# A change to a kernel

A Trainium2 kernel in raw Bass. Each change is traced through the code before it is run; then its result is given, and at the end why.

## The inputs

From the reference program:

~~~python
kernel_name = 'mk_gnn_preln_d4_gnn_r8_2a85a8'
~~~

The reference program's inputs, by name, type and shape:

~~~text
x: float32 [12500, 32]
src: int32 [212500]
dst: int32 [212500]
edge_type_16: int32 [212500]
edge_type_86: int32 [212500]
edge_weight: float32 [212500]
edge_weight1: float32 [212500, 1]
L0_gnn_weight: float32 [8, 32, 32]
L0_gnn_w_comp: float32 [16, 8]
L1_gnn_W: float32 [3, 32, 32]
L1_gnn_b: float32 [32]
L2_gnn_weight: float32 [16, 32, 32]
L2_gnn_w_comp: float32 [86, 16]
L2_gnn_self_loop_weight: float32 [32, 32]
L2_gnn_A1_w: float32 [32, 32]
L2_gnn_A1_b: float32 [32]
L2_gnn_A2_w: float32 [32, 32]
L2_gnn_A2_b: float32 [32]
L2_gnn_rel_emb: float32 [86, 32]
~~~

## The kernel

This version passes the check below. Parts that the changes do not touch are left out, as marked.

~~~python
from contextlib import ExitStack
import numpy as np
import concourse.bass as bass
from concourse import mybir
from concourse.alu_op_type import AluOpType as ALU
F32 = mybir.dt.float32
I32 = mybir.dt.int32
BF16 = mybir.dt.bfloat16
ACT = mybir.ActivationFunctionType
X_AXIS = mybir.AxisListType.X
XY_AXES = mybir.AxisListType.XY
P = 128
N = 12500
E = 212500
D = 32
# ... lines 16 to 29 left out
PG = {s: n * SBG for s, n in BLOCKS.items()}
# ... lines 31 to 33 left out
W2 = 256
FIELDS = 5
SPLIT = 3 * D
# ... lines 37 to 43 left out
UNIT = {s: SLOTS // len(h) for s, h in HIDDEN.items()}
TURNS = {s: n // UNIT[s] for s, n in BLOCKS.items()}
# ... lines 46 to 52 left out
assert NPAD % BUCKET == 0 and sum(n for _, n in BATCHES) == NBK and NSB % 2 == 0 and SORTS * BODY <= NG
# ... lines 54 to 68 left out
SW = NPAD + W2
# ... lines 70 to 93 left out
def gnn_kernel(nc, x, src, dst, et16, et86, ew, ew1, w0, comp0, w1, b1, w2, comp2, selfw,
# ... lines 95 to 104 left out
    with ctx:
        def sb(name, shape, dt=F32):
            return ctx.enter_context(nc.sbuf_tensor(name, shape, dt))
        def sem(name):
            return ctx.enter_context(nc.semaphore(name))
# ... lines 110 to 161 left out
        half_tiles = sb("half_tiles", [P, 2 * BT * SPLIT], BF16)
# ... lines 163 to 165 left out
        row_splits = [r.rearrange("p (t c) -> p t c", c=SPLIT) for r in row_splits]
# ... lines 167 to 173 left out
        to_oh = {s: [onehot_piece(s, 2 + j).rearrange("p (k w) -> p k w", w=W2) for j in range(2)] for s in BLOCKS}
        row_stage = [[tbuf[:, h, a * PIECES[0][1] * ROW2:(a + 1) * PIECES[0][1] * ROW2].rearrange("p (r c) -> p r c", c=ROW2)
                      for h in range(2)] for a in range(2)]
        slot_rows = [m[:, 640:976].bitcast(BF16).rearrange("p (k c) -> p k c", c=SPLIT) for m in (mem_a, mem_b)]
# ... lines 178 to 190 left out
        over_cap, over_far = small[13:15]
        ew_here = small[15]
        low_col = sb("low_col", [P, NBK], BF16)
        low_row = sb("low_row", [NBK, CAP], BF16)
        overdone = sb("overdone", [P, 1])
        stat = sb("stat", [P, 3, 4, BT])
        hst = sb("hst", [P, P])
        ht = sb("ht", [P, P])
        sums_t = sb("sums_t", [P, 2 * P])
        t0buf = [flat[:, j * 4 * R0 * D:(j + 1) * 4 * R0 * D] for j in range(2)]
        hst4, ht4 = sums_t[:, 0:P], [mem_a[:, j * P:(j + 1) * P] for j in range(2)]
        ht2 = sums_t[0:2 * D, 0:P]
        tsq = sb("tsq", [P, 2 * D])
        tcent = sb("tcent", [P, 2 * D])
        tmean = sb("tmean", [P, 2])
        tdev = sb("tdev", [P, 2])
        iota_i = arena[:, 2752:2752 + P].bitcast(I32)
        iota = sb("iota", [P, P])
        pcol_i = sb("pcol_i", [P, 1], I32)
        pcol = sb("pcol", [P, 1])
        ident = sb("ident", [P, P])
        ones = sb("ones", [P, P])
        zero = sb("zero", [P, 1])
        iota2 = sb("iota2", [P, W2], BF16)
        pcol2 = sb("pcol2", [P, 2])
        ident_h = sb("ident_h", [P, P], BF16)
        ones_h = sb("ones_h", [P, P], BF16)
        not_before = sb("not_before", [P, P], BF16)
        unit3 = sb("unit3", [SPLIT, D])
        w0_s = mem_b[0:B0, :]
        comp0_s = sb("comp0_s", [B0, 2, 4, D])
        w0f = mem_a[:, 512:512 + R0 * D]
        w1_s = sb("w1_s", [D, 3, D])
        w021 = sb("w021", [2 * D, D])
        w12 = sb("w12", [P, D])
        b1_s = sb("b1_s", [1, D])
        w2_s = arena[0:B2, SLOTS * CH * NARROW:SLOTS * CH * NARROW + 1024].rearrange("p (i o) -> p i o", o=D)
        comp2_s = sb("comp2_s", [B2, R2])
        w2f = sb("w2f", [P, 2 * FIRST * len(PIECES), D + 1])
        rel_const = sb("rel_const", [P, 2 * FIRST * len(PIECES)])
        unit_self = sb("unit_self", [2 * D, D])
        a1 = sb("a1", [D, D + 1])
        a2 = sb("a2", [D, D + 1])
        a2a1 = sb("a2a1", [P, 2 * D + D + 1])
        y_const = sb("y_const", [1, 2 * D + D + 1])
        relt = sb("relt", [D, R2])
        drow_f = O[0:HG, 0:2 * GROUP].rearrange("p (h n) -> p h n", h=2)
        drow_i = drow_f.bitcast(I32)
        dst_i = big[:, 0:CH].bitcast(I32)
        edge_rows = [big[0:HG, 4096 + 2 * GROUP * j:4096 + 2 * GROUP * (j + 1)].rearrange("p (h n) -> p h n", h=2) for j in range(4)]
        src_r, et_r, ew1_r, ew_r = edge_rows
        dst_f = big[:, 2048:2048 + NG * CH]
        bounds_b = half_tiles[:, 0:2 * NG].bitcast(I32)
        next_i = half_tiles[:, 2 * NG:4 * NG].bitcast(I32)
        next_at = half_tiles[:, 2 * NG:4 * NG].bitcast(F32)
        ends = half_tiles[:, 4 * NG:4 * NG + NG * (CH - 1)].rearrange("p (g c) -> p g c", c=CH - 1)
        least = [arena[0:1, 2240 + 256 * j:2240 + 256 * j + NG + 1] for j in range(2)]
        least_i = least[1][:, 0:NG].bitcast(I32)
        mm_f = sb("mm_f", [HG, 2, 2])
        mm_i = sb("mm_i", [HG, 2], I32)
        mm_w = sb("mm_w", [HG, 2], I32)
        flag = sb("flag", [P, 1])
        mask = sb("mask", [P, NT])
        raw = sb("raw", [P, CH])
        att2 = sb("att2", [P, CH])
        node = sb("node", [P, 1])
        flag_i = sb("flag_i", [1, 1], I32)
        key, keyed = mem_b[:, :], mem_a[:, :]
        trow = tbuf[:, 0, 0:GROUP].bitcast(I32)
        base = sb("base", [P, 1])
        found = sb("found", [P, 2])
        last_e = own_u[:, 0:NT]
        target = sb("target", [P, CH], I32)
        got = sb("got", [P, CH])
        edge = sb("edge", [P, CH])
        ps_wide = ctx.enter_context(nc.psum_tensor("ps_wide", [P, 4, 512], F32))
        ps_agg = ctx.enter_context(nc.psum_tensor("ps_agg", [P, 512], F32))
        ps_t = ctx.enter_context(nc.psum_tensor("ps_t", [P, 512], F32))
        ps_z = ctx.enter_context(nc.psum_tensor("ps_z", [P, 512], F32))
        ps_h = ctx.enter_context(nc.psum_tensor("ps_h", [P, 512], F32))
        edge_turned = [t[:, 0:4 * HG].rearrange("p (c g) -> p c g", c=4) for t in (ps_agg, ps_t)]
# ... lines 272 to 277 stand in the diff
        turned = [t[:, 0:BT * 36].rearrange("p (t c) -> p t c", c=36) for t in (ps_t, ps_h)]
        wide = ps_wide[:, :, :].rearrange("p a b -> p (a b)")
        first_in_ps = ps_z[:, 0:WIN]
        att_p = ps_z[:, 128:128 + 2 * CH].rearrange("p (c a) -> p c a", a=2)
        last_in_ps = ps_z[:, 160:160 + CH]
        even = ps_t[:, 0:CH * D].rearrange("p (c d) -> p c d", d=D)
        odd_half = msg2[:, :, :, :].rearrange("p c a d -> p (c a d)")[:, 0:CH * D].rearrange("p (c d) -> p c d", d=D)
        y_own = [ps_wide[:, 2, 0:CH * (D + 1)].rearrange("p (c d) -> p c d", d=D + 1),
                 ps_h[:, 0:CH * (D + 1)].rearrange("p (c d) -> p c d", d=D + 1)]
        s_x = sem("x_loaded")
        s_src = sem("sources_and_types16_loaded")
        s_rowf = sem("edge_rows_as_floats")
        s_eturned = sem("edge_columns_turned")
        s_etaken = sem("edge_columns_copied")
        s_dst = sem("targets_loaded")
        s_next = sem("following_targets_loaded")
        s_ew = sem("both_weights_loaded")
        s_et86 = sem("types86_loaded")
        s_rows = sem("target_rows_loaded")
        s_wa = sem("first_layers_weights_loaded")
        s_wb = sem("later_layers_weights_loaded")
        s_pad = sem("padding_set")
        s_iota = sem("iota_made")
        s_const = sem("constants_made")
        s_mm = sem("group_bounds_made")
        s_meta_w = sem("group_bounds_written")
        s_meta_r = sem("group_bounds_read")
        s_idx = sem("row_numbers_known")
        s_w0p = sem("w0_product")
        s_w0c = sem("w0_copied")
        s_flagp = sem("unsorted_counts_ready")
        s_flag = sem("unsorted_flag_ready")
        s_lused = sem("target_row_used")
        s_lrow = sem("target_row_loaded")
        s_lstored = sem("last_edges_stored")
        s_lnext = sem("last_edges_group_wanted")
        s_ldst = sem("last_edges_targets_loaded")
        s_lgot = sem("last_edges_gathered")
        s_w2p = sem("w2_product")
        s_w2c = sem("w2_copied")
        s_out = sem("output_written")
        s_carry = sem("waits_carried")
        tile = [{n: sem(f"tile0_{n}") for n in ("h_ready", "h_staged", "h_turned", "ht_ready", "made", "copied")},
                {n: sem(f"tile1_{n}") for n in ("h_staged", "h_turned", "ht_ready", "made")}]
        tile.append({n: sem(f"tile2_{n}") for n in ("staged", "h_staged", "h_turned", "ht_ready", "made")})
        s_t0 = [sem("table0_stored_0"), sem("table0_stored_1")]
        s_t2 = [sem("table2_stored_0"), sem("table2_stored_1")]
        s_round = sem("table2_round_made")
        s_copied = sem("table2_products_copied")
        s_final = sem("tile_summed")
        s_z = sem("tile_z_product")
        blk = [{n: sem(f"block{e}_{n}") for n in names.split()} for e, names in enumerate(
            ("read u_ready u_stored", "u_ready u_stored", "u_ready u_stored", "read u_ready u_stored", "read u_ready"))]
        s_turned = sem("block_turned")
        s_cent = sem("block_centred")
        s_sq = sem("block_squared")
        s_var = sem("block_variance_ready")
        s_std = sem("block_deviation_ready")
        s_tvar = sem("tile_variance_ready")
        s_tstd = sem("tile_deviation_ready")
        s_oh = sem("sort_buckets_compared")
        s_rank = sem("sort_ranks_multiplied")
        s_sm = sem("sort_places_compared")
        s_weights = sem("sort_weights_by_bucket")
        s_placed = sem("sort_placed")
        s_lcolumn = sem("sort_low_numbers_ready")
        s_lturned = sem("sort_low_numbers_turned")
        s_lrowed = sem("sort_low_numbers_copied")
        s_lows = sem("sort_low_numbers_stored")
        s_odd = sem("irregular_counts_ready")
        s_odds = sem("irregular_counts_summed")
        s_irr = sem("irregular_flag_ready")
        s_xh = sem("rows_high_part")
        s_xr = sem("rows_less_high_part")
        s_xm = sem("rows_middle_part")
        s_xs = sem("rows_split")
        s_bc = [sem(f"low_numbers_spread_{j}") for j in range(RING)]
        s_from = sem("sources_compared")
        s_got = sem("slots_rows_picked")
        s_to = sem("targets_compared")
# ... lines 358 to 378 left out
        sums = [{n: sem(f"sum{s}_{n}") for n in (("onehot_ready", "sums_ready") if s == 3 else ())} for s in range(5)]
# ... lines 380 to 383 left out
        attn, more = [{n: sem(f"attention_{m}_{n}") for n in ("y_window", "turned", "laid_out", "y_own", "scores",
# ... lines 385 to 390 left out
        ROW0 = [0, 0, SPLIT, 0, 0]
# ... lines 392 to 471 left out
        def _(sp):
            def last_edges(to, a, done, n=E):
                at = (NG - 1) * GROUP
                full, rest = (n - at) // CH, (n - at) % CH
                sp.dma_start(to[0:full, :], a[at:at + full * CH].rearrange("(p c) -> p c", c=CH)).then_inc(done, 16)
                sp.dma_start(to[full:full + 1, 0:rest], a[at + full * CH:n].rearrange("(o c) -> o c", o=1)).then_inc(done, 16)
            def edge_array(to, a, done, n=E):
                c0 = (NG - 1) * CH
                sp.dma_start(to[:, 0:c0].rearrange("p (g c) -> p g c", c=CH),
                             a[0:(NG - 1) * GROUP].rearrange("(g p c) -> p g c", p=P, c=CH)).then_inc(done, 16)
                last_edges(to[:, c0:c0 + CH], a, done, n)
            def edge_lines(to, a, done):
                for h in range(2):
                    for r0, r1 in ((0, 96), (96, HG - h)):
                        sp.dma_start(to[r0:r1, h, :],
# ... lines 487 to 552 left out
            def store_nodes(e, to, of):
                view = nodes[to].rearrange("(t p) c -> p t c", p=P)
# ... lines 555 to 579 left out
        def _(pool):
# ... lines 581 to 641 left out
        def _(act):
# ... lines 643 to 668 left out
            def norm_blocks(n, width):
                for i in range(NB + 1):
                    if i < NB:
                        square(n, i)
                    if i > 0:
# ... lines 674 to 676 left out
                        if n == 3:
                            clear_turned(n, i - 1, SPLIT)
# ... lines 679 to 722 left out
            def pick_and_lay_out(s, h):
# ... lines 724 to 763 left out
                def pick_block(i, e):
                    for q, (b0, n) in enumerate(BATCHES):
# ... lines 766 to 769 left out
                        nc.scalar.copy(slot_rows[b][:, 0:n, :], picked_rows(b)[:, 0:n, 0:SPLIT]).then_inc(s_slot, 1)
# ... lines 771 to 854 left out
            def build_piece(t, h):
                r0, n = PIECES[h]
                if h == 0:
                    act.wait_ge(tile[2]["made"], t + 1)
                    act.wait_ge(blk[2]["u_ready"], t + 1)
                    carry_wait(act)
                    for a in range(2):
                        nc.scalar.copy(big[2 * D:2 * D + D + 1, bass.ds(t * (2 * P) + a * P, P)],
                                       ps_h[2 * D * a:2 * D * a + D + 1, P:2 * P])
                act.wait_ge(s_t2[h % 2], t * 64 + (16 if h < 2 else 48))
                carry_wait(act)
                for a in range(2):
                    nc.scalar.copy(row_stage[a][h % 2][:, 0:n, PAIR:PAIR + D],
                                   O[:, bass.ds(t * (2 * D) + a * D, D)].unsqueeze(1).to_broadcast([P, n, D]))
                for bank, a, g, at, r, m in piece_rounds(h):
                    act.wait_ge(s_round, t * BUILT + (4 * h + bank + 1))
                    nc.scalar.copy(row_stage[a][h % 2][:, at:at + m, 0:PAIR],
                                   made_banks[bank][:, 0:m * PAIR].rearrange("p (r c) -> p r c", c=PAIR)).then_inc(s_copied, 1)
                act.wait_ge(s_copied, t * BUILT + (4 * h + 5))
                for a in range(2):
                    view = table2[bass.ds(t * (2 * P * RP) + a * (P * RP), P * RP), :].rearrange("(p r) c -> p (r c)", p=P)
                    act.dma_start(view[:, r0 * ROW2:(r0 + n) * ROW2],
                                  row_stage[a][h % 2][:, 0:n, :].rearrange("p r c -> p (r c)")).then_inc(s_t2[h % 2], 16)
            def turn_own_rows():
                m = tile[1]
                for j in range(2 * NB):
                    act.wait_ge(m["h_turned"], 4 * BLOCKS[1] + j + 2)
                    nc.scalar.copy(big[SPLIT:P, j * HB * P:(j + 1) * HB * P], own_turned_to(j)).then_inc(m["ht_ready"], 1)
            def build_table0():
                m = tile[0]
                def stage(q):
                    nc.scalar.copy(hst4, H[:, q * P:(q + 1) * P]).then_inc(m["h_staged"], 1)
                def turn(q):
                    act.wait_ge(m["h_turned"], q + 1)
                    nc.scalar.copy(ht4[q % 2], ps_h[:, 0:P]).then_inc(m["ht_ready"], 1)
                stage(0)
                turn(0)
                stage(1)
                for q in range(QUADS):
                    if q + 1 < QUADS:
                        turn(q + 1)
                    if q + 2 < QUADS:
                        stage(q + 2)
                    if q > 1:
                        act.wait_ge(s_t0[q % 2], 16 * (q // 2))
                    for h in range(2):
                        act.wait_ge(m["made"], 4 * q + 2 * h + 2)
                        nc.scalar.copy(t0buf[q % 2][:, h * 1024:(h + 1) * 1024],
                                       wide[:, h * 1024:(h + 1) * 1024]).then_inc(m["copied"], 1)
            act.sem_inc(s_lrowed, 1)
            act.sem_inc(s_lows, 16)
            norm_blocks(0, 1)
            act.wait_ge(s_w0p, 1)
            nc.scalar.copy(w0f, ps_z[:, :]).then_inc(s_w0c, 1)
            act.wait_ge(tile[0]["h_ready"], 1)
            build_table0()
            act.wait_ge(s_idx, 1)
            lay_out_rows(0)
            act.wait_ge(s_irr, 1)
            irregular = act.value_load(irregular_i[0:1, 0:1], min_val=0, max_val=1)
            norm_blocks(1, 2)
            lay_out_first(1)
            split_rows(0, 0, lambda i: ubuf[0][i])
            pick_and_lay_out(1, 0)
            act.sem_inc(s_copied, 1)
            for h in range(2):
                act.sem_inc(s_t2[h], 16)
            lay_out_first(2)
            split_rows(1, 1, lambda i: ubuf[1][i], turn_own_rows)
            pick_and_lay_out(2, 1)
            act.wait_ge(s_idx, 2)
            attend()
            norm_blocks(3, 1)
            lay_out_first(4)
            split_rows(2, 3, lambda i: cols(H, i, D))
            pick_and_lay_out(4, 2)
        @block.tensor
        def _(pe):
            def add_rows(s, k, b, done):
                for c in range(CH):
# ... lines 935 to 940 stand in the diff
                g = turn_group(s, i, f, k)
                windows = bounds_of_group(pe, g)[1]
                pe.wait_ge(s_ready, (SUMMED[s] + f * SLOTS + k + 1) + i * SLOTS)
                add_rows(s, k, k % 2, s_summed)
                with pe.If(windows > 0):
                    with pe.Fori(0, windows) as w:
                        pe.reg_add(more_windows, more_windows, 1)
                        pe.wait_ge(s_more_ready, pe.snap(more_windows))
                        add_rows(s, k, k % 2, s_more_summed)
            def rank_edges(i):
                pe.wait_ge(s_oh, i + 1)
                for r in range(4):
                    at = slice(392 * r, 392 * (r + 1))
                    nc.tensor.matmul(ps_wide[:, r, 0:392], not_before[:, :], bucket_oh[:, at], start=True, stop=False)
                    last = nc.tensor.matmul(ps_wide[:, r, 0:392], ones_h[:, :], counted[:, at], start=False, stop=True)
                last.then_inc(s_rank, 1)
            def place_edges(i):
                pe.wait_ge(s_sm, i + 1)
                pe.wait_ge(s_weights, 3 * i + 3)
                carry_wait(pe)
                for j in range(SBC):
                    last = nc.tensor.matmul(ps_z[:, 0:FIELDS * NBK], place_oh[:, j, :], moved[:, j, :, :].rearrange("p f b -> p (f b)"),
                                            start=(j == 0), stop=(j == SBC - 1))
                last.then_inc(s_placed, 1)
            def turn_lows(i):
                pe.wait_ge(s_lcolumn, i + 1)
                pe.wait_ge(s_lrowed, i + 1)
                carry_wait(pe)
                nc.tensor.matmul(ps_h[0:NBK, 0:CAP], low_col[:, :], ident_h[:, :], start=True, stop=True).then_inc(s_lturned, 1)
            def later_products():
                pe.wait_ge(s_flagp, 1)
                nc.tensor.matmul(ps_z[0:1, 0:1], flag[:, :], ones[:, 0:1], start=True, stop=True)
                pe.wait_ge(s_wb, 16 * WB_DMAS)
                for r, o0 in enumerate(range(0, D, 5)):
                    if r >= 4:
                        pe.wait_ge(s_w2c, r - 3)
                    for o in range(o0, min(o0 + 5, D)):
                        last = nc.tensor.matmul(ps_wide[0:D, r % 4, (o - o0) * R2:(o - o0 + 1) * R2], w2_s[:, :, o],
                                                comp2_s[:, :], start=True, stop=True)
                    last.then_inc(s_w2p, 1)
                nc.tensor.matmul(ps_z[0:D + 1, 64:64 + R2], a1[:, :], relt[:, :], start=True, stop=True)
                nc.tensor.matmul(ps_z[0:D + 1, 192:192 + D + 1], a2[:, :], a1[:, :], start=True, stop=True).then_inc(s_w2p, 1)
            def sum_edges(s):
                if s == 0:
                    for a, b in SORT_PARTS:
                        with pe.Fori(a, b) as i:
                            for e in range(2):
                                rank_edges(2 * i + e)
                                for j in range(SORT):
                                    c, k = divmod(e * SORT + j, SLOTS)
                                    if j == SORT - 1:
                                        place_edges(2 * i + e)
                                    multiply_group(s, 3 * i + c, k)
                                turn_lows(2 * i + e)
                        if b == SETUP:
                            later_products()
                    with pe.Fori(3 * SORTS, STEPS) as i:
                        for k in range(SLOTS):
                            multiply_group(s, i, k)
                    pe.wait_ge(s_odd, 1)
                    nc.tensor.matmul(ps_z[:, 0:1], ones[:, :], overdone[:, :], start=True, stop=True).then_inc(s_odds, 1)
            def turn_own(t):
                pe.wait_ge(tile[1]["h_staged"], t + 1)
                carry_wait(pe)
                nc.tensor.transpose(ps_h[0:2 * D, 0:P], hst[:, 0:2 * D], ident[:, :]).then_inc(tile[1]["h_turned"], 1)
            def own_products(t):
                pe.wait_ge(tile[1]["ht_ready"], t + 1)
                carry_wait(pe)
                nc.tensor.matmul(ps_z[:, 0:D], ht2, w021[:, :], start=True, stop=False)
                nc.tensor.matmul(ps_z[:, 0:D], ones[0:1, :], b1_s[:, :], start=False, stop=True).then_inc(tile[1]["made"], 1)
            def pick_and_sum(s, h):
                if s == 2:
                    made, turned, built = [pe.alloc_register(f"pe_{n}") for n in ("made", "turned", "built")]
                    for r in (made, turned, built):
                        pe.reg_mov(r, 0)
                def pick(i, e, q, sums=False):
                    b0, n = BATCHES[q % NBATCH]
                    if s < 4 and (e > 0 or q > 1):
                        pe.wait_ge(s_wgh, ((BEFORE[h] + e) * NBATCH + q - 1) + i * NBATCH)
                        carry_wait(pe)
                    if sums:
                        next_pair(pe, i * TURN + e * TURN, made, sum_pair)
                    pe.wait_ge(s_from, ((BEFORE[h] + e) * NBATCH + q + RING + 1) + i * (UNIT[s] * NBATCH))
                    for k in range(n):
                        for a in range(2):
                            rows, by = rows_of(2 * (b0 + k) + a), from_oh[s][q % 2][:, a, k * CAP:(k + 1) * CAP]
                            if s == 2:
                                for j in range(3):
                                    last = nc.tensor.matmul(whole_rows(q % 2)[:, k, :], by, rows[:, j * D:(j + 1) * D],
                                                            start=(a == 0 and j == 0), stop=(a == 1 and j == 2))
                            else:
                                last = nc.tensor.matmul(picked_rows(q % 2)[:, k, 0:SPLIT], by, rows, start=(a == 0), stop=(a == 1))
                    last.then_inc(s_got, 1)
                def send(i, e, q):
                    b0, n = BATCHES[q]
                    if q == 0:
                        pe.wait_ge(s_sbadd, (BEFORE[h] + e + 1) + i * UNIT[s])
                        carry_wait(pe)
                    if s == 4:
                        pe.wait_ge(s_to, (e * NBATCH + q + 1) + i * (UNIT[s] * NBATCH))
                        carry_wait(pe)
                    pe.wait_ge(s_slot, ((BEFORE[h] + e) * NBATCH + q + 1) + i * (UNIT[s] * NBATCH))
                    for k in range(n):
                        last = nc.tensor.matmul(block_sums[s][0:SPLIT, 0:W2], slot_rows[q % 2][:, k, :], to_oh[s][q % 2][:, k, :],
                                                start=(b0 + k == 0), stop=(b0 + k == NBK - 1))
                    last.then_inc(s_sent, 1)
                def pick_weighed(i, f, first, last):
                    if first:
                        for q in range(3):
                            pick(i, f, q)
                    for q in range(NBATCH):
                        if s == 1:
                            t = 4 * i + (4 * f + q // 2)
                            own_products(t) if q % 2 else turn_own(t)
                        if s == 2 and not first:
                            next_piece(pe, (q - 3) % 4, turned, built, build_piece)
                        sums = s == 2 and q % 4 == 3 and (q >= 7 or not first)
                        if q + 3 < NBATCH or not last:
                            pick(i, f, q + 3, sums)
                        elif sums:
                            next_pair(pe, i * TURN + f * TURN, made, sum_pair)
                        if s == 2 and q % 4 == 2 and not first:
                            next_part(pe, made, turned, turn_pair)
                        if q in HIDDEN[s]:
                            multiply_group(s, i, HIDDEN[s][q], f)
                        send(i, f, q)
                    if s == 2 and last:
                        next_pieces(pe, range(1, 4), turned, built, build_piece)
                        next_part(pe, made, turned, turn_pair)
                        next_pair(pe, i * TURN + (f + 1) * TURN, made, sum_pair)
                        next_pieces(pe, range(4), turned, built, build_piece)
                        next_part(pe, made, turned, turn_pair)
                def pick_turn(i, f, last):
                    for e in range(UNIT[s]):
                        for q in range(NBATCH):
                            if q + 1 < NBATCH or e + 1 < UNIT[s] or not last:
                                pick(i, f * UNIT[s] + e, q + 1)
                            send(i, f * UNIT[s] + e, q)
                            if q in HIDDEN[s]:
                                multiply_group(s, i, e * len(HIDDEN[s]) + HIDDEN[s][q], f)
                pe.wait_ge(s_xs, (h + 1) * NB)
                if s == 2:
                    pe.wait_ge(tile[1]["ht_ready"], 4 * BLOCKS[1] + 2 * NB)
                if s == 4:
                    pick(0, 0, 0)
                    with pe.Fori(0, TURNS[s] - 1) as i:
                        pick_turn(i, 0, False)
                    pick_turn(0, TURNS[s] - 1, True)
                else:
                    pick_weighed(0, 0, True, False)
                    with pe.Fori(0, TURNS[s] - 2) as i:
                        pick_weighed(i, 1, False, False)
                    pick_weighed(0, TURNS[s] - 1, False, True)
                if TURNS[s] * SLOTS < GROUPS[s]:
                    with pe.Fori(TURNS[s], GROUPS[s] // SLOTS) as i:
                        for k in range(SLOTS):
                            multiply_group(s, i, k)
                with pe.If(irregular > 0):
                    for n, g in irregular_groups(pe, s):
                        windows = bounds_of_group(pe, g)[1]
                        pe.wait_ge(s_gready, (IRREGULAR[s] + 1) + n)
                        add_rows(s, 0, 0, s_gsummed)
                        with pe.If(windows > 0):
                            with pe.Fori(0, windows) as w:
                                pe.reg_add(more_windows, more_windows, 1)
                                pe.wait_ge(s_more_ready, pe.snap(more_windows))
                                add_rows(s, 0, 0, s_more_summed)
                if s == 2:
                    next_pieces(pe, range(4), turned, built, build_piece)
                    def norm_and_build(t):
                        sum_pair(t)
                        turn_pair(t)
                        for h4 in range(len(PIECES)):
                            build_piece(t, h4)
                    each_left_pair(pe, made, norm_and_build)
            def sum_pair(t):
                m = tile[2]
                pe.wait_ge(m["staged"], t + 1)
                for a in range(2):
                    last = nc.tensor.matmul(pair_sums[:, a * D:(a + 1) * D], sums_t[:, a * P:(a + 1) * P], w12[:, :], start=True, stop=True)
                last.then_inc(s_z, 1)
            def turn_pair(t):
                m = tile[2]
                pe.wait_ge(m["h_staged"], t + 1)
                nc.tensor.transpose(ps_h[:, 0:P], hst[:, :], ident[:, :]).then_inc(m["h_turned"], 1)
            def build_piece(t, h):
                m = tile[2]
                if h == 0:
                    pe.wait_ge(m["ht_ready"], t + 1)
                    carry_wait(pe)
                    y = ps_h[0:2 * D + D + 1, P:2 * P]
                    nc.tensor.matmul(y, a2a1[:, :], ht[:, :], start=True, stop=False)
                    nc.tensor.matmul(y, y_const[:, :], ones[0:1, :], start=False, stop=True).then_inc(m["made"], 1)
                pe.wait_ge(s_copied, t * BUILT + (4 * h + 1))
                carry_wait(pe)
                for bank, a, g, at, r, n in piece_rounds(h):
                    nc.tensor.matmul(made_banks[bank][:, 0:n * PAIR], ht[quarter(g), :],
                                     w2f[quarter(g), 2 * r:2 * (r + n), :].rearrange("p r c -> p (r c)"),
                                     start=True, stop=False)
                for bank, a, g, at, r, n in piece_rounds(h):
                    nc.tensor.matmul(made_banks[bank][:, 0:n * PAIR].rearrange("p (r c) -> p r c", c=D + 1)[:, :, D],
                                     ones[D * g:D * g + 1, :], rel_const[D * g:D * g + 1, 2 * r:2 * (r + n)],
                                     start=False, stop=True).then_inc(s_round, 1)
            def turn_own_rows():
                m = tile[1]
                for j in range(2 * NB):
                    pe.wait_ge(m["h_staged"], 4 * BLOCKS[1] + j // 2 + 1)
                    pe.wait_ge(m["ht_ready"], 4 * BLOCKS[1] + max(0, j - 1))
                    for k in range(HB):
                        t = j * HB + k
                        last = nc.tensor.transpose(own_turned_to(j)[:, k * P:(k + 1) * P], H[:, t * D:(t + 1) * D], ident[:, :])
                    last.then_inc(m["h_turned"], 1)
            def turn_onehots(rows):
                for c in range(CH):
                    nc.tensor.transpose(ps_wide[0:WIN, c // 4, (c % 4) * P:(c % 4 + 1) * P], rows[:, c, :], ident[:, :])
            def turn_y(done):
                nc.tensor.transpose(ps_wide[0:WIN, 3, 0:D + 1], ywin[:, :], ident[0:D + 1, 0:D + 1]).then_inc(done, 1)
            def pick_y(b, done):
                for c in range(CH):
                    last = nc.tensor.matmul(y_own[b][:, c, :], onehot_t[:, c, :], yw[:, :], start=True, stop=True)
                last.then_inc(done, 1)
            def add_messages(k, done):
                for c in range(CH):
                    last = nc.tensor.matmul(ps_agg[0:2 * D, 0:WIN], msg[:, c, :], onehots3[k][:, c, :],
                                            start=(c == 0), stop=(c == CH - 1))
                last.then_inc(done, 1)
            def attend():
                q = sums[3]
                count = pe.alloc_register("pe_more")
                pe.reg_mov(count, 0)
                pe.wait_ge(q["onehot_ready"], 1)
                turn_onehots(onehots3[0])
                pe.wait_ge(attn["y_window"], 1)
                turn_y(attn["turned"])
                pe.wait_ge(attn["laid_out"], 1)
                pick_y(0, attn["y_own"])
# ... lines 1177 to 1189 stand in the diff
                        with pe.If(windows > 0):
                            with pe.Fori(0, windows) as w:
                                pe.reg_add(count, count, 1)
                                n = pe.snap(count)
                                pe.wait_ge(more["onehot_ready"], n)
                                carry_wait(pe)
                                turn_onehots(onehots3[k])
                                pe.wait_ge(more["y_window"], n)
                                carry_wait(pe)
                                turn_y(more["turned"])
                                pe.wait_ge(more["laid_out"], n)
                                carry_wait(pe)
                                pick_y(b, more["y_own"])
                                pe.wait_ge(more["messages"], n)
                                add_messages(k, more["sums_ready"])
            def turn_blocks(e):
                s, c = blk[e], CHN[e]
                pe.wait_ge(s_added, ADDED[e])
                for i in range(NB):
                    if i > 1:
                        pe.wait_ge(s["u_ready" if e == 1 else "read"], i - 1)
                    for k in range(BT):
                        t = i * BT + k
                        to, at = turned[i % 2], slice(t * P, (t + 1) * P)
                        if e == 0:
                            last = nc.tensor.transpose(to[:, k, 0:c], big[0:c, at], ident[0:c, 0:c])
                        elif e == 3:
                            last = nc.tensor.matmul(to[:, k, 0:D], big[0:c, at], unit_self[:, :], start=True, stop=True)
                        else:
                            last = nc.tensor.matmul(to[:, k, 0:D], big[0:SPLIT, at], unit3[:, :], start=True, stop=True)
                    last.then_inc(s_turned, 1)
            pe.sem_inc(s_got, 2)
            pe.sem_inc(s_sent, 2)
            pe.sem_inc(tile[1]["h_turned"], 1)
            pe.sem_inc(tile[1]["made"], 1)
            pe.wait_ge(s_wa, 144)
            w0v = w0_s[:, :].rearrange("b (r a o) -> b a r o", a=2, o=D)
            for a in range(2):
                last = nc.tensor.matmul(ps_z[:, :].rearrange("p (r o) -> p r o", o=D),
                                        comp0_s[:, a, :, :].rearrange("b k i -> b (k i)"), w0v[:, a, :, :],
                                        start=(a == 0), stop=(a == 1))
            last.then_inc(s_w0p, 1)
            pe.wait_ge(s_const, 1)
            pe.wait_ge(s_w0c, 1)
            m = tile[0]
            def turn_quad(q):
                pe.wait_ge(m["h_staged"], q + 1)
                nc.tensor.transpose(ps_h[:, 0:P], hst4, ident[:, :]).then_inc(m["h_turned"], 1)
            def turn_edges(b):
                of, (h, c0) = b // 4, divmod(b % 4, 2)
                lines, n = (src_r, et_r, drow_f, ew1_r, ew_r)[of], HG - h
                if of < 3:
                    pe.wait_ge(s_rowf, of + 1)
                else:
                    pe.wait_ge(s_ew, 192)
                if b > 1:
                    pe.wait_ge(s_etaken, b - 1)
                for j in range(4):
                    last = nc.tensor.transpose(edge_turned[b % 2][:, j, 0:n],
                                               lines[0:n, h, :].rearrange("g (p c) -> g c p", c=CH)[:, 4 * c0 + j, :], ident[0:n, 0:n])
                last.then_inc(s_eturned, 1)
            turn_quad(0)
            for q in range(QUADS):
                if 0 < q <= 20:
                    turn_edges(q - 1)
                pe.wait_ge(m["ht_ready"], q + 1)
                if q + 1 < QUADS:
                    turn_quad(q + 1)
                for j in range(4):
                    if q > 0 and j % 2 == 0:
                        pe.wait_ge(m["copied"], 2 * q - 1 + j // 2)
                    at = slice(j * D, (j + 1) * D)
                    nc.tensor.matmul(ps_wide[:, j, :], ht4[q % 2][at, :], w0f[at, :], start=True, stop=True).then_inc(m["made"], 1)
            pe.wait_ge(s_meta_r, 32)
            sum_edges(0)
            pe.wait_ge(s_irr, 1)
            irregular = pe.value_load(irregular_i[0:1, 0:1], min_val=0, max_val=1)
            pe.wait_ge(s_lrowed, NSB + 1)
            turn_blocks(0)
            pick_and_sum(1, 0)
# ... lines 1270 to 1277 left out
        def _(dve):
# ... lines 1279 to 1340 left out
            def add_window(s, start):
                r0, r1 = ROW0[s], ROW0[s] + CHN[s]
                into = big[r0:r1, bass.ds(start, WIN)]
                V.tensor_tensor(into, into, ps_agg[r0:r1, 0:WIN], ALU.add)
# ... lines 1345 to 1396 left out
            def join_weights():
# ... lines 1398 to 1418 left out
                V.tensor_scalar(w12[SPLIT:P, :], w12[SPLIT:P, :], 2.0, None, ALU.mult)
# ... lines 1420 to 1474 left out
            def compare_places(i):
# ... lines 1476 to 1482 left out
                for j in range(SBC):
                    V.tensor_scalar(place_oh[:, j, :], iota2[:, 0:CAP], ranks[:, j:j + 1], None, ALU.is_equal)
# ... lines 1485 to 1497 left out
            def find_irregular():
                V.tensor_scalar(over_cap, most, float(CAP - 1), None, ALU.is_gt)
                V.tensor_scalar(over_far, furthest, float(W2), None, ALU.is_gt)
# ... lines 1501 to 1524 left out
            def pick_and_sum(s, h):
# ... lines 1526 to 1539 left out
                def compare_targets(i, e, q):
                    b0, n = BATCHES[q % NBATCH]
                    dve.wait_ge(s_sent, count(i, e, q, 1))
                    for k in range(n):
                        op = V.tensor_scalar(to_oh[s][q % 2][:, k, :], iota2[:, :], at_f[:, e % UNIT[s], b0 + k:b0 + k + 1], None, ALU.is_equal)
                    return op
                def add_block(i, e):
# ... lines 1547 to 1549 left out
                    into = (big[SPLIT:P, bass.ds(start, W2)] if s == 2 else big[0:SPLIT, bass.ds(start, W2)])
                    if s == 2:
                        for j in range(3):
                            op = V.tensor_tensor(into, into, ps_agg[j * D:(j + 1) * D, 0:W2], ALU.add)
                            if j < 2:
                                dve.drain()
                    else:
                        op = V.tensor_tensor(into, into, ps_t[0:SPLIT, 0:W2], ALU.add)
# ... lines 1558 to 1561 left out
                def pick_weighed(i, f, first, last):
# ... lines 1563 to 1568 left out
                    for q in range(NBATCH + ((8 if s == 2 else 4) if last else 0)):
# ... lines 1570 to 1577 left out
                        if q < NBATCH:
# ... lines 1579 to 1581 left out
                            if s == 1:
                                V.tensor_reduce(rows, picked_rows(b)[:, 0:n, 0:SPLIT].rearrange("p k (j d) -> p k d j", j=3), X_AXIS, ALU.add)
# ... lines 1584 to 1596 left out
                        if goes(q - 2):
                            n, b = BATCHES[(q - 2) % NBATCH][1], q % 2
                            dve.wait_ge(s_mid, count(i, f, q, -1))
                            V.tensor_tensor(slot_rows[b][:, 0:n, 2 * D:SPLIT], by_tile(rest[b][:, 0:n * D]),
# ... lines 1601 to 1727 left out
            def weigh(k, g, n, m):
# ... lines 1729 to 1743 left out
                for a, to in enumerate((even, odd_half)):
                    V.tensor_tensor(to, pairs[:, :, a, 0:D], att_p[:, :, a].unsqueeze(2).to_broadcast([P, CH, D]), ALU.mult)
# ... lines 1746 to 1753 left out
            def attend():
# ... lines 1755 to 1765 left out
                with dve.Fori(0, STEPS) as i:
                    for k in range(SLOTS):
# ... lines 1768 to 1775 left out
                        V.tensor_tensor(into, into, ps_agg[0:2 * D, 0:WIN], ALU.add)
                        with dve.If(windows > 0):
                            dve.reg_mov(at, start)
                            V.tensor_copy(cur[:, :], drel[:, bass.ds(g * CH, CH)])
                            with dve.Fori(0, windows) as w:
# ... lines 1781 to 1791 left out
                                V.tensor_tensor(into, into, ps_agg[0:2 * D, 0:WIN], ALU.add)
# ... lines 1793 to 1826 left out
            V.tensor_scalar(ident_h[:, :], iota[:, :], pcol[:, 0:1], None, ALU.is_equal)
            V.tensor_scalar(not_before[:, :], iota[:, :], pcol[:, 0:1], -1.0, ALU.is_le, ALU.mult)
            V.tensor_copy(iota2[:, 0:P], iota[:, :])
            V.tensor_scalar(iota2[:, P:W2], iota[:, :], float(P), None, ALU.add)
# ... lines 1831 to 1856 left out
            def take_edges(b, to):
# ... lines 1858 to 1860 left out
                V.tensor_copy(to.rearrange("p (g c) -> p c g", c=CH)[:, 4 * c0:4 * c0 + 4, h * HG:h * HG + n],
# ... lines 1862 to 1890 left out
            for h, first, to in ((0, 0, 0), (1, SECOND, HALVES * SBG)):
                n = (HALVES - first) * SBG
                V.tensor_copy(group_at[:, to:to + n].rearrange("p (i g) -> p i g", g=SBG),
# ... lines 1894 to 2047 left out
~~~

## The check

Each version is built for the chip and then run in the instruction-level simulator with its race detector on. The run must end, and the outputs must be finite and agree with the reference within bounds. A version can fail by a data race, a semaphore race, a deadlock, NaN or inf, wrong values, a read of memory that it has not written, or a refusal by the build. The simulator fills memory that was never written with NaN and refuses most reads of bytes that still belong to an earlier tile. The race detector takes semaphore waits and drains, with what follows from them, as order. Queue order serves between TensorE's matmuls and transposes, except in the row-tile case below; on another engine it does not order a compute instruction's write after an earlier compute instruction's read, whatever the distance. It also counts as data races, when nothing orders them, two engines on one PSUM bank and 32-partition quadrant, reads included; two matmuls from different row tiles of one tiling mode into one bank and quadrant; and two Pool instructions in which different Q7 cores both read or both write the same 16 partitions, the cores being counted from each operand's start partition. A wait on an engine's compute instruction covers its earlier compute instructions. Most reads of SBUF or PSUM bytes last written under another tensor's name are refused, padding included.

## Change 1, to the kernel above

~~~diff
--- before.py
+++ after.py
@@ -272,6 +272,8 @@
         made_banks = [ps_wide[:, 1, :], ps_wide[:, 3, :], ps_t[:, :], ps_z[:, :]]
         pair_sums = ps_wide[:, 0, 256:256 + 2 * D]
         block_sums = {1: ps_t, 2: ps_agg, 4: ps_t}
+        unused_sums = {s: t[0:D, W2:2 * W2] for s, t in block_sums.items()}
+        unused_sums[3] = ps_agg[SPLIT:P, W2:2 * W2]
         first_w = ps_t[:, 0:WIN]
         low_at, up_at = [ps_t[:, 96 + SBC * j:96 + SBC * (j + 1)] for j in range(2)]
         restart = ps_t[:, 160:160 + RUN * SBC]
@@ -935,6 +937,9 @@
                     last = nc.tensor.matmul(ps_agg[ROW0[s]:ROW0[s] + CHN[s], 0:WIN], narrow[:, k, c, 0:CHN[s]], onehots[b][:, c, :],
                                             start=(c == 0), stop=(c == CH - 1))
                 last.then_inc(done, 1)
+            def stay_busy(n, to):
+                for _ in range(n):
+                    nc.tensor.matmul(to, ident_h[:, 0:D], iota2[:, :], start=True, stop=True)
             more_windows = pe.alloc_register("pe_more_windows")
             pe.reg_mov(more_windows, 0)
             def multiply_group(s, i, k, f=0):
@@ -1177,13 +1182,16 @@
                 with pe.Fori(0, STEPS) as i:
                     for k in range(SLOTS):
                         g, b = i * SLOTS + k, k % 2
+                        stay_busy(6, unused_sums[3])
                         pe.wait_ge(q["onehot_ready"], g + 2)
                         turn_onehots(onehots3[(k + 1) % SLOTS])
                         pe.wait_ge(attn["y_window"], g + 2)
                         carry_wait(pe)
                         turn_y(attn["turned"])
+                        stay_busy(6, unused_sums[3])
                         pe.wait_ge(attn["messages"], g + 1)
                         add_messages(k, q["sums_ready"])
+                        stay_busy(6, unused_sums[3])
                         pe.wait_ge(attn["laid_out"], g + 2)
                         pick_y(1 - b, attn["y_own"])
                         windows = bounds_of_group(pe, g)[1]
~~~

### Trace

1. The hunks in order.
 - Hunk 1 adds `unused_sums`: for s = 1, 2, 4 `t[0:D, W2:2 * W2]` of ps_t, ps_agg, ps_t; for 3 `ps_agg[SPLIT:P, W2:2 * W2]`, that is partitions 96 to 127, columns 256 to 511.
 - Hunk 2 adds `stay_busy(n, to)`: n matmuls with stationary `ident_h[:, 0:D]`, moving `iota2[:, :]`, `start=True, stop=True`, no semaphore.
 - Hunk 3 calls `stay_busy(6, unused_sums[3])` three times per group in the tensor engine's `attend`: before the onehot wait, after `turn_y`, and after `add_messages`.

2. Shapes and dtypes. `ident_h` is [P, P] BF16, so the stationary operand is 128 by 32. `iota2` is [P, W2] BF16, 128 by 256. The output is 32 partitions by 256 fp32. SPLIT = 3 * 32 = 96, so the output starts at partition 96, a legal column tile, and 256 fp32 is 1 KiB inside one 2 KiB bank. The contraction is 128 rows, so the row tile is the full array. Legal.

3. Are the operands written? `V.tensor_scalar(ident_h[:, :], ...)`, `V.tensor_copy(iota2[:, 0:P], ...)` and `V.tensor_scalar(iota2[:, P:W2], ...)` write them all during setup, under their own names. The tensor engine has waited on `s_const` before the table work, and later on `s_from` and the others, which VectorE raises long after. `ident_h` is already read by `turn_lows`. Both reads are ordered after the writes.

4. Do the new writes share a bank and quadrant with another engine? ps_agg has 512 fp32 per partition, one full bank. The new writes touch quadrant 3 (partitions 96 to 127) of it. In attention, `add_messages` writes `ps_agg[0:2 * D, 0:WIN]`, partitions 0 to 63, and VectorE reads `ps_agg[0:2 * D, 0:WIN]`, quadrants 0 and 1. A different quadrant of one bank may be accessed at once, by the Trainium skill's PSUM page. No conflict with those reads.

5. Who else uses ps_agg quadrant 3? `add_rows` for stage s writes `ROW0[s]:ROW0[s] + CHN[s]`, with ROW0 = [0, 0, 96, 0, 0], so stage 2 uses partitions 96 upward. VectorE's `add_window` reads `ps_agg[r0:r1, 0:WIN]` there for s = 2. Also `block_sums[2]` is ps_agg, rows 0 to 95. `edge_turned` uses all partitions of ps_agg in setup, read by VectorE's `take_edges`. Are those reads finished before attention begins on the tensor engine?

6. Before the loop, the tensor engine waits `q["onehot_ready"]` at 1, `attn["y_window"]` at 1 and `attn["laid_out"]` at 1. The onehots of the attention are made after stage 2's adds if VectorE runs in program order. VectorE's `attend` follows its `pick_and_sum(2, ...)`; the producer lines are left out. A wait on an engine's compute instruction covers its earlier compute instructions, so a VectorE increment of `onehot_ready` would cover the last `add_window(2)`. ScalarE enters `attend()` only after `pick_and_lay_out(2, 1)`. The waits stand before the first `stay_busy`, so the stage 2 reads lie before it.

7. After attention: stage 4 puts its block sums in ps_t and its group sums in ps_agg with ROW0 0. `turn_blocks(3)` writes `turned`, in ps_t and ps_h. Nothing printed reads quadrant 3 after it. What of has_written bits? `start=True` clears the bits of the 2 KiB bank for the quadrants written, here quadrant 3 only. `add_messages` accumulates in quadrants 0 and 1 across c, and `stay_busy` is issued before or after its whole chain, never inside.

8. TensorE against TensorE: the 18 matmuls per group overwrite the same bytes. Queue order serves except across row tiles of one tiling mode. `add_messages` uses `msg[:, c, :]`, 128 rows, so row tile 0 with full height; `stay_busy` also. `turn_y` reads `ywin` of 33 rows at the base partition and writes ps_wide bank 3, and `pick_y` writes ps_wide bank 2 or ps_h, both other banks. No row-tile clash in ps_agg.

9. Semaphores. The added matmuls carry no increment, so counts stay: trip g = 0 still waits `onehot_ready` 2, `y_window` 2, `messages` 1, `laid_out` 2; the last trip is shifted in nothing. Could `carry_wait(pe)` be separated from its wait? It stands before `turn_y` directly, and `stay_busy` comes after. The first call sits before the wait on `onehot_ready`, touching no shared buffer. `add_messages` directly follows its wait on `messages`.

10. Values: `unused_sums[3]` is read by nobody; iota values up to 255 times identity are finite and exact. The entries for 1, 2 and 4 are only views and are never passed. `t[0:D, W2:2 * W2]` has 512 columns, in bounds.

11. Inner window path: in `pe.If(windows > 0)` `add_messages` repeats in quadrants 0 and 1, and the next trip's `stay_busy` is again in quadrant 3.

12. The riskiest access is ps_agg partitions 96 to 127 against VectorE's stage 2 reads and its attention reads; the first is closed by `pe.wait_ge(q["onehot_ready"], 1)`, the second by the quadrant split `ps_agg[0:2 * D, 0:WIN]`. The forecast is a pass.

Verdict before the run: it passes the check (chance of passing: 88 in 100).

### Result

The version passed the check.

## Why change 1 passed

A near version failed with a data race:

~~~text
PsumBankConflict: PSUM bank conflict (core 0): DVE READ(ps_agg) and the earlier PE WRITE(ps_agg) both use PSUM bank 4, partitions 0-31, and nothing orders them: the earlier instruction is PE instruction #3472 and engine DVE is only synchronized with PE instructions through #3470.
Prior Instruction I-8432 :  PE Matmult out=[dt.float32@ps_agg_set+256:[[512, 32], [1, 256]]] in=[dt.bfloat16@iota2_set:[[256, 128], [1, 256]], dt.bfloat16@ident_h_set:[[128, 128], [1, 32]]] start_tensor_calc=True stop_tensor_calc=True tile_size=(128, 32) tile_position=(0, 0) 
[cut]
~~~

From that version to this one:

~~~diff
--- before.py
+++ after.py
@@ -272,6 +272,7 @@
         made_banks = [ps_wide[:, 1, :], ps_wide[:, 3, :], ps_t[:, :], ps_z[:, :]]
         pair_sums = ps_wide[:, 0, 256:256 + 2 * D]
-        spare_sums = ps_agg[0:D, 256:256 + W2]
         block_sums = {1: ps_t, 2: ps_agg, 4: ps_t}
+        unused_sums = {s: t[0:D, W2:2 * W2] for s, t in block_sums.items()}
+        unused_sums[3] = ps_agg[SPLIT:P, W2:2 * W2]
         first_w = ps_t[:, 0:WIN]
         low_at, up_at = [ps_t[:, 96 + SBC * j:96 + SBC * (j + 1)] for j in range(2)]
@@ -937,7 +938,7 @@
                                             start=(c == 0), stop=(c == CH - 1))
                 last.then_inc(done, 1)
-            def stay_busy(n):
+            def stay_busy(n, to):
                 for _ in range(n):
-                    nc.tensor.matmul(spare_sums, ident_h[:, 0:D], iota2[:, :], start=True, stop=True)
+                    nc.tensor.matmul(to, ident_h[:, 0:D], iota2[:, :], start=True, stop=True)
             more_windows = pe.alloc_register("pe_more_windows")
             pe.reg_mov(more_windows, 0)
@@ -1020,5 +1021,4 @@
                 def pick(i, e, q, sums=False):
                     b0, n = BATCHES[q % NBATCH]
-                    stay_busy(3)
                     if s < 4 and (e > 0 or q > 1):
                         pe.wait_ge(s_wgh, ((BEFORE[h] + e) * NBATCH + q - 1) + i * NBATCH)
@@ -1039,5 +1039,4 @@
                 def send(i, e, q):
                     b0, n = BATCHES[q]
-                    stay_busy(2)
                     if q == 0:
                         pe.wait_ge(s_sbadd, (BEFORE[h] + e + 1) + i * UNIT[s])
@@ -1184,4 +1183,5 @@
                     for k in range(SLOTS):
                         g, b = i * SLOTS + k, k % 2
+                        stay_busy(6, unused_sums[3])
                         pe.wait_ge(q["onehot_ready"], g + 2)
                         turn_onehots(onehots3[(k + 1) % SLOTS])
@@ -1189,6 +1189,8 @@
                         carry_wait(pe)
                         turn_y(attn["turned"])
+                        stay_busy(6, unused_sums[3])
                         pe.wait_ge(attn["messages"], g + 1)
                         add_messages(k, q["sums_ready"])
+                        stay_busy(6, unused_sums[3])
                         pe.wait_ge(attn["laid_out"], g + 2)
                         pick_y(1 - b, attn["y_own"])
~~~

The riskiest place is `ps_agg`, which VectorE reads while the tensor engine runs ahead. In `attend`, none of the three `stay_busy(6, unused_sums[3])` has a wait of its own on VectorE's add of the messages. The line that keeps them right is `unused_sums[3] = ps_agg[SPLIT:P, W2:2 * W2]`: partitions 96 to 127. The attention's reads are `ps_agg[0:2 * D, 0:WIN]`, partitions 0 to 63. The rule is in the task's check and the PSUM skill page: two engines collide per bank and 32-partition quadrant, whatever the columns.

The near version wrote `spare_sums = ps_agg[0:D, 256:256 + W2]`, partitions 0 to 31 of the same bank, from `stay_busy(3)` in `pick` and `stay_busy(2)` in `send`, ahead of their waits. Its message names a PE write at `ps_agg_set+256` over 32 partitions and a DVE read of `ps_agg` in partitions 0-31; VectorE was synchronized only through #3470, the write was #3472. The DVE instruction is cut; likely it is the `add_window` read. Other columns did not help. This version drops both calls and makes three new ones in `attend`, on another quadrant; the quadrant alone was not tried at the old places.

Stage 2's sums do use quadrant 3; `pe.wait_ge(q["onehot_ready"], 1)` likely orders those reads, but its increment is not printed.

On a chip. No chip run of this version is shown, and a pass in the simulator leaves that open.

The trace in hindsight. Step 4 decided it: quadrant 3 against a read of quadrants 0 and 1; step 8 rightly kept row tiles apart in `ps_agg`. Step 10 is false in "has 512 columns": `t[0:D, W2:2 * W2]` has 256 columns, 256 to 511; it is in bounds still. Step 9's "touching no shared buffer" is false as worded: the first call writes `ps_agg`, whose quadrants 0 and 1 `add_messages` writes and VectorE reads; only its quadrant is its own there. Step 7's "Nothing printed reads quadrant 3 after it" holds in the printed lines, since stage 4 has ROW0 0 and its block sums lie in ps_t. Step 6 rested on left-out lines for who raises `onehot_ready`; the run settles that the order with stage 2's reads exists in the simulator, not which line gives it.

To carry over. When filler matmuls write PSUM without waits, check their bank and 32-partition quadrants, not their columns, against every other engine's access that may still be running, including earlier stages that used that quadrant.
